# A change to a kernel

A Trainium2 kernel in Tile. Each change is traced through the code before it is run; then its result is given, and at the end why.

## The inputs

From the reference program:

~~~python
kernel_name = 'mk_perceiver_d2_seqx_r4_8e91da'
~~~

The reference program's inputs, by name, type and shape:

~~~text
x: float32 [32, 64, 256]
ctx_1024: float32 [32, 1601, 256]
mask_BxS2_ik0: int32 [32, 1601]
L0_xattn_wq: float32 [256, 256]
L0_xattn_bq: float32 [256]
L0_xattn_wk: float32 [256, 256]
L0_xattn_bk: float32 [256]
L0_xattn_wv: float32 [256, 256]
L0_xattn_bv: float32 [256]
L0_xattn_wo: float32 [256, 256]
L0_xattn_bo: float32 [256]
L0_attn_basis_q: float32 [32, 256]
L0_attn_phase_q: float32 [256, 32]
L0_attn_amp_q: float32 [256, 32]
L0_attn_basis_k: float32 [32, 256]
L0_attn_phase_k: float32 [256, 32]
L0_attn_amp_k: float32 [256, 32]
L0_attn_basis_v: float32 [32, 256]
L0_attn_phase_v: float32 [256, 32]
L0_attn_amp_v: float32 [256, 32]
L0_attn_basis_o: float32 [32, 256]
L0_attn_phase_o: float32 [256, 32]
L0_attn_amp_o: float32 [256, 32]
L0_ffn_Wg: float32 [256, 1]
L0_ffn_Wq: float32 [256, 256]
L0_ffn_Wk: float32 [256, 256]
L0_ffn_Wv: float32 [256, 256]
L0_ffn_Wo: float32 [256, 256]
L1_xattn_q_w: float32 [256, 256]
L1_xattn_q_b: float32 [256]
L1_xattn_k_w: float32 [256, 256]
L1_xattn_k_b: float32 [256]
L1_xattn_v_w: float32 [256, 256]
L1_xattn_v_b: float32 [256]
L1_attn_ln_gamma: float32 [256]
L1_attn_ln_beta: float32 [256]
L1_attn_w_qkv: float32 [256, 3072]
L1_attn_w_out: float32 [1024, 256]
L1_attn_log_temp: float32 [1]
L1_ffn_Wq: float32 [256, 512]
L1_ffn_bq: float32 [512]
L1_ffn_bn_gamma: float32 [64]
L1_ffn_bn_beta: float32 [64]
L1_ffn_sub_key0: float32 [32, 32]
L1_ffn_sub_key1: float32 [32, 32]
L1_ffn_expert_down: float32 [256, 256]
L1_ffn_expert_up: float32 [256, 256]
~~~

## The kernel

This version passes the check below. Parts that the changes do not touch are left out, as marked.

~~~python
import math
from contextlib import ExitStack
import concourse.bass as bass
import concourse.tile as tile
from concourse import bass_isa, mybir
from concourse._compat import with_exitstack
from concourse.masks import make_identity
F32 = mybir.dt.float32
F32R = mybir.dt.float32r
BF16 = mybir.dt.bfloat16
I32 = mybir.dt.int32
AF = mybir.ActivationFunctionType
ALU = mybir.AluOpType
AX = mybir.AxisListType
PSUM = bass.MemoryType.PSUM
DRAM = bass.MemoryType.DRAM
P = 128
NB, NQ, D = 32, 64, 256
NT = NB * NQ // P
NTOK = NB * NQ
NG = NB // 4
NK = 1601
NCH = (NK + P - 1) // P
NKP = NCH * P
NKE = NK + 1
KEYGROUPS = [(0, 3), (3, 3), (6, 3), (9, 2), (11, 2)]
KG = 3 * P
NATGROUPS = [(0, 401), (401, 400), (801, 400), (1201, 400)]
PARTS = (0, 0, 0, 1, 1, 2)
QPARTS = (0, 1, 2, 0, 1, 0)
NH = 32
INNER = 1024
MAGIC = 12582912.0
NEG = -1.0e30
class Kernel:
    def __init__(self, ctx, tc, ins, out):
# ... lines 37 to 39 left out
        self.const = ctx.enter_context(tc.tile_pool(name="const", bufs=1))
        self.X = self.const.tile([P, NT, D], F32, tag="X", name="X")
        self.ident = self.const.tile([P, P], F32, tag="ident", name="ident")
        make_identity(nc, self.ident)
        self.identb = self.const.tile([P, P], BF16, tag="identb", name="identb")
        nc.vector.tensor_copy(self.identb, self.ident)
        self.mhalf = self.const.tile([P, NT], F32, tag="mhalf", name="mhalf")
        nc.gpsimd.memset(self.mhalf, -0.5)
        self.sc = ctx.enter_context(tc.tile_pool(name="sa1_sc", bufs=1))
        keep = ctx.enter_context(tc.tile_pool(name="keep", bufs=1, space=DRAM))
        self.hd = keep.tile([P, NT, D], F32, tag="hd", name="hd")
        self.wid = keep.tile([2, P, 3 * INNER], BF16, tag="wid", name="wid")
        self.wod = keep.tile([P, 8, D], BF16, tag="wod", name="wod")
        self.mh = self.const.tile([P, NT], F32, tag="mh", name="mh")
    def evac(self, dst, src):
        self.flip ^= 1
        if self.flip:
            self.nc.scalar.copy(dst, src)
        else:
            self.nc.vector.tensor_copy(dst, src)
    def load_natural(self, dst, src):
        self.nc.sync.dma_start(dst, src.rearrange("(n p) m -> p n m", p=P))
    def load_cols(self, pool, src, n, name):
        t = pool.tile([P, n], F32, tag=name, name=name)
        with self.nc.allow_non_contiguous_dma(reason="a bias, once"):
            self.nc.sync.dma_start(t, src.rearrange("(n p) -> p n", p=P))
        return t
    def load_row(self, pool, src, n, name):
        t = pool.tile([P, n], F32, tag=name, name=name)
        self.nc.sync.dma_start(t, src.unsqueeze(0).to_broadcast([P, n]))
        return t
    def load_weight(self, pool, name):
        w = pool.tile([P, 2, D], F32, tag=name, name=name)
        self.load_natural(w, self.ins[name])
        return w
    def load_weight_T(self, pool, ps, name):
        raw = pool.tile([P, 2, D], F32, tag="wraw", name=f"raw_{name}", bufs=2)
        self.load_natural(raw, self.ins[name])
        w = pool.tile([P, 2, D], F32, tag=name, name=name)
        for ic in range(2):
            tp = ps.tile([P, 512], F32, tag="mm", name=f"tp_{name}_{ic}")
            for oc in range(2):
                self.nc.tensor.transpose(
                    tp[:, oc * P : (oc + 1) * P], raw[:, oc, ic * P : (ic + 1) * P], self.ident
                )
            self.evac(w[:, ic, :], tp[:, :D])
        return w
    def inv_sqrt(self, pool, var, eps, name):
        nc = self.nc
        shape = list(var.shape)
        v = pool.tile(shape, F32, tag="isq_v", name=f"{name}_v")
        y = pool.tile(shape, F32, tag="isq_y", name=f"{name}_y")
        t = pool.tile(shape, F32, tag="isq_t", name=f"{name}_t")
# ... lines 93 to 100 left out
    def norm_stats(self, pool, src, name):
        nc = self.nc
        st = pool.tile([P, NT, 6], F32, tag="ln_st", name=f"{name}_st")
        mv = pool.tile([P, NT, 2], F32, tag="ln_mv", name=f"{name}_mv")
        for t in range(NT):
            nc.vector.bn_stats(st[:, t, :], src[:, t, :])
            nc.vector.bn_aggr(mv[:, t, :], st[:, t, :])
        return mv, self.inv_sqrt(pool, mv[:, :, 1], 1e-5, name)
    def layernorm_T(self, pool, ps, dst, name):
        nc = self.nc
        mv, rstd = self.norm_stats(pool, self.X, name)
        for g in range(4):
            xn = pool.tile([P, 4, D], F32, tag="ln_xn", name=f"{name}_xn{g}", bufs=2)
# ... lines 114 to 119 left out
            for cc in range(2):
                tp = ps.tile([P, 512], F32, tag="mm", name=f"{name}_tp{g}_{cc}")
# ... lines 122 to 126 left out
    def project(self, ps, w, xT, col, n, name):
        t = ps.tile([P, 512], F32, tag="mm", name=name)
        for cc in range(2):
            self.nc.tensor.matmul(
                t[:, :n], w[:, cc, col : col + P], xT[:, cc, :], start=(cc == 0), stop=(cc == 1)
            )
        return t
    def rsqrt(self, pool, var, eps, name):
        nc = self.nc
        shape = list(var.shape)
        v = pool.tile(shape, F32, tag="rq_v", name=f"{name}_v")
        y = pool.tile(shape, F32, tag="rq_y", name=f"{name}_y")
        t = pool.tile(shape, F32, tag="rq_t", name=f"{name}_t")
# ... lines 140 to 146 left out
    def split_fp32r(self, pool, src, name, tag):
        nc = self.nc
        hi = pool.tile(list(src.shape), F32R, tag=f"{tag}_hi", name=f"{name}_hi")
        lo = pool.tile(list(src.shape), F32R, tag=f"{tag}_lo", name=f"{name}_lo")
        nc.vector.tensor_copy(hi, src)
        nc.vector.tensor_tensor(lo, src, hi.bitcast(F32), ALU.subtract)
        return hi, lo
    def cosine(self, pool, dst, ph, name, tags):
# ... lines 155 to 159 left out
        n = pool.tile(shape, F32, tag=tags[0], name=f"{name}_n")
        r = pool.tile(shape, F32, tag=tags[1], name=f"{name}_r")
# ... lines 162 to 169 left out
    WNAMES = (
# ... lines 171 to 173 left out
    def load_x(self, t, n):
        xin = self.ins["x"].rearrange("b q d -> (b q) d").rearrange("(t p) d -> p t d", p=P)
        self.nc.sync.dma_start(self.X[:, t : t + n, :], xin[:, t : t + n, :])
    def biases(self, wp, n, which):
        b = self.WNAMES[n][3]
        got = []
        for x in which:
            full = self.ins[b % x if n else b + x]
            if x == "v":
                got.append(self.load_row(wp, full, D, f"b{x}{n}"))
            else:
                got.append(self.load_cols(wp, full, 2, f"b{x}{n}"))
        return got
    def stream_setup(self, wp, bg, bank):
# ... lines 188 to 193 left out
        self.wT = wp.tile([P, D], F32, tag="wT", name="wT")
        self.woT = wp.tile([NH, D], F32, tag="woT", name="woT")
        self.basT = wp.tile([P, 2, P], F32, tag="basT", name="basT")
        ph = bg.tile([P, 2, 4 * NH], F32, tag="kz", name="ph")
        am = bg.tile([P, 2, 4 * NH], F32, tag="pT", name="am")
        bas = bg.tile([P, D], F32, tag="kT", name="bas")
# ... lines 200 to 207 left out
        self.own = wp.tile([P, 8], F32, tag="own", name="own")
# ... lines 209 to 211 left out
        self.blk = wp.tile([P, P], F32, tag="blk", name="blk")
# ... lines 213 to 215 left out
        self.blkb = wp.tile([P, P], BF16, tag="blkb", name="blkb")
        nc.vector.tensor_copy(self.blkb, self.blk)
        yield
        self.eye = wp.tile([P, NQ], F32, tag="eye", name="eye")
        nc.vector.tensor_tensor(self.eye, self.ident[:, :64], self.ident[:, 64:], ALU.add)
        tri = bg.tile([P, P], F32, tag="oT", name="tri")
# ... lines 222 to 226 left out
        self.tri = wp.tile([P, NQ], F32, tag="tri", name="tri64")
# ... lines 228 to 230 left out
        self.v2 = wp.tile([P, 4, 8, 32], F32, tag="v2", name="v2")
        nc.gpsimd.memset(self.v2, 0.0)
        nc.gpsimd.memset(self.v2[:, :, :, 16:17], 1.0)
        w = bg.tile([P, 2, 4 * NH], F32, tag="e", name="w_holo")
# ... lines 235 to 239 left out
        for oc in range(2):
# ... lines 241 to 244 left out
        for oc in range(2):
# ... lines 246 to 258 left out
        for c0 in (0, half):
            n = min(half, NK - c0)
            mi = bg.tile([NB, half], I32, tag="kz", name=f"mi{c0}")
# ... lines 262 to 264 left out
            mf = bg.tile([NB, half], BF16, tag="pT", name=f"mf{c0}")
# ... lines 266 to 268 left out
    def temperature(self):
        nc, sc = self.nc, self.sc
        lt = sc.tile([P, 1], F32, tag="lt", name="sa1_lt")
# ... lines 272 to 276 left out
        tr = sc.tile([P, 1], F32, tag="tr", name="sa1_tr")
        tg = sc.tile([P, 1], F32, tag="tg", name="sa1_tg")
# ... lines 279 to 286 left out
    def affine_grids(self, bg):
        nc = self.nc
        self.gb = []
        for i, x in enumerate(("gamma", "beta")):
# ... lines 291 to 296 left out
            m = self.sc.tile([P, 1], F32, tag="gb_m", name=f"sa1_{x}_m")
# ... lines 298 to 300 left out
            t = bg.tile([P, D], F32, tag="sp", name=f"sa1_{x}_t")
# ... lines 302 to 306 left out
    def weight_pieces(self, which):
        if which == "L1_attn_w_qkv":
            return [
                (self.ins[which][i * P : (i + 1) * P, c : c + 256], self.wid[i, :, c : c + 256])
                for i in range(2) for c in range(0, 3 * INNER, 256)
            ]
        return [
            (
                self.ins[which][i * P : (i + 1) * P, :], self.wod[:, i, :]
            )
            for i in range(8)
        ]
    def weight_max(self, bg, which, got):
        nc = self.nc
        for i, (src, _) in enumerate(self.weight_pieces(which)):
            shape = [P] + list(src.shape)[1:]
            w = bg.tile(shape, F32, tag="sp", name=f"{which}_a{i}")
# ... lines 324 to 331 left out
    def weight_grid(self, which, got):
        m = self.all_max(self.sc, got, f"{which}_am")
        yield
        self.wscale[which] = self.grid(self.sc, m, f"{which}_g")
        yield
    def weight_round(self, bg, which):
        nc = self.nc
        for i, (src, dst) in enumerate(self.weight_pieces(which)):
            shape = [P] + list(src.shape)[1:]
            w = bg.tile(shape, F32, tag="sp", name=f"{which}_b{i}")
# ... lines 342 to 344 left out
            r = bg.tile(shape, BF16, tag="spr", name=f"{which}_r{i}")
# ... lines 346 to 350 left out
    def twice_normed(self, small, bg, t):
        nc = self.nc
        h = bg.tile([P, D], F32, tag="sp", name=f"sa1_h{t}")
        for i, src in enumerate((self.X[:, t, :], h)):
            name = f"sa1_n{i}_{t}"
            st = small.tile([P, 2, 6], F32, tag="st", name=f"{name}_st")
            mv = small.tile([P, 2, 2], F32, tag="mv", name=f"{name}_mv")
# ... lines 358 to 371 left out
    def stream(self):
        nc, tc, ins = self.nc, self.tc, self.ins
        with ExitStack() as ctx:
            def pool(tag, bufs=1, **kw):
                return ctx.enter_context(tc.tile_pool(name=f"st_{tag}", bufs=bufs, **kw))
# ... lines 377 to 389 left out
            ps_t = pool("pst", 2, space=PSUM)
            ps_m = pool("psm", 2, space=PSUM)
            ps_a = pool("psa", 1, space=PSUM)
            ctx.enter_context(tc.manual_schedule())
            self.rows = dram.tile([NB, 3, NKP], BF16, tag="rows", name="rows")
            self.wscale = {}
            acc = ps_a.tile([P, 8, NQ], F32, tag="acc", name="acc")
            nc.vector.memset(acc, 0.0)
            def layer(b):
                return b // NB
            def nrows(b):
                return (96, 98) if layer(b) == 0 else (97, 99)
            def bank(name):
                return ps_m.tile([P, 512], F32, tag="mm", name=name)
            def normed(g, name):
                x = self.X[:, 2 * g : 2 * g + 2, :]
                st = small.tile([P, 2, 6], F32, tag="st", name=f"{name}_st{g}")
                mv = small.tile([P, 2, 2], F32, tag="mv", name=f"{name}_mv{g}")
                for t in range(2):
                    nc.vector.bn_stats(st[:, t, :], x[:, t, :])
                    nc.vector.bn_aggr(mv[:, t, :], st[:, t, :])
                rstd = self.rsqrt(small, mv[:, :, 1], 1e-5, f"{name}_rs{g}")
                yield
                xn = bg.tile([P, 2, D], F32, tag="xn", name=f"{name}_xn{g}")
                for t in range(2):
                    nc.vector.tensor_scalar(
                        xn[:, t, :], x[:, t, :], mv[:, t, 0:1], rstd[:, t : t + 1],
                        ALU.subtract, ALU.mult,
                    )
                yield
                tp = bank(f"{name}_xt{g}")
                for cc in range(2):
                    for t in range(2):
                        nc.tensor.transpose(
                            tp[:, (2 * cc + t) * P : (2 * cc + t + 1) * P],
                            xn[:, t, cc * P : (cc + 1) * P], self.ident,
                        )
                xT = bg.tile([P, 2, 2 * P], F32, tag="xT", name=f"{name}_xT{g}")
                nc.scalar.copy(xT, tp.rearrange("p (c n) -> p c n", c=2))
                yield
                return xT
            def project(dst, w, xT, name):
                t = bank(name).rearrange("p (c n) -> p c n", c=2)
                for oc in range(2):
                    for cc in range(2):
                        nc.tensor.matmul(
                            t[:, oc, :], w[:, cc, oc * P : (oc + 1) * P], xT[:, cc, :],
                            start=(cc == 0), stop=(cc == 1),
                        )
                return t
            qsts = {}
            def queries(n, g):
                name = f"xa{n}"
                if g == 0 and n == 1:
                    self.load_natural(self.wq, ins[self.WNAMES[n][0]])
                xT = yield from normed(g, name)
                qp = project(None, self.wq, xT, f"{name}_qp{g}")
                qf = bg.tile([P, 2, 2 * P], F32, tag="qf", name=f"{name}_qf{g}")
                for oc in range(2):
                    nc.vector.tensor_scalar(
                        qf[:, oc, :], qp[:, oc, :], self.bq[n][:, oc : oc + 1],
                        0.25 if n else 1.0, ALU.add, ALU.mult,
                    )
                yield
                qs = bg.tile([P, 3, 2, 2 * P], BF16, tag="e", name=f"{name}_qs{g}")
                nc.vector.tensor_copy(qs[:, 0], qf)
                nc.gpsimd.tensor_tensor(qf, qf, qs[:, 0], ALU.subtract)
                yield
                nc.vector.tensor_copy(qs[:, 1], qf)
                nc.gpsimd.tensor_tensor(qs[:, 2], qf, qs[:, 1], ALU.subtract)
                yield
                qd = dq.tile([3, D, 2 * P], BF16, tag="qd", name=f"{name}_qd{g}")
                nc.sync.dma_start(qd.rearrange("s (c p) n -> p s c n", p=P), qs)
                yield
                yield
                q = kq.tile([P, 16, 2 * P], BF16, tag="qst", name=f"{name}_qst{g}")
                for s, part in enumerate(QPARTS):
                    nc.sync.dma_start(
                        q[16 * s : 16 * s + 16], qd[part].rearrange("(h d) n -> d h n", d=16)
                    )
                if n == 1:
                    nc.gpsimd.memset(q[96:97], 1.0)
                qsts[NG * n + g] = q
                yield
            def heads_out(raw, name, f=""):
# ... lines 475 to 480 left out
                rs = small.tile([P, 16], F32, tag="rs", name=f"{name}_rc")
                nc.vector.reciprocal(rs, tp[:, :, 16])
                o = bg.tile([P, 16, 16], F32, tag=f + "o", name=f"{name}_o")
# ... lines 484 to 488 left out
            def flipped(o, name, f=""):
                tp = bank(f"{name}_oT").rearrange("p (c n) -> p c n", n=P)
                for c in range(2):
                    nc.tensor.transpose(tp[:, c, :], o[:, c * P : (c + 1) * P], self.ident)
                oT = bg.tile([P, 2, P], F32, tag=f + "oT", name=f"{name}_oTs")
                nc.scalar.copy(oT, tp[:, :2, :])
                yield
                return oT
            def finish(n, t):
                name = f"xa{n}_{t}"
                raw = bg.tile([P, 8, NQ], F32, tag="fraw", name=f"{name}_raw")
# ... lines 500 to 518 left out
            def attention(g, name, qT, kT, mask, out):
                def own_keys(t, c):
                    kz = bg.tile([P, 2, 8, NQ], F32, tag="kz", name=f"{name}_kz{g}_{t}_{c}")
                    for b in range(2):
                        nc.gpsimd.tensor_tensor(
                            kz[:, b],
                            kT[:, c, (2 * t + b) * NQ : (2 * t + b + 1) * NQ]
                            .unsqueeze(1).to_broadcast([P, 8, NQ]),
                            self.own.unsqueeze(2).to_broadcast([P, 8, NQ]), ALU.mult,
                        )
                        yield
                    return kz
                for t in range(2):
                    e = bg.tile([P, 2, 8, NQ], F32, tag="e", name=f"{name}_e{g}_{t}")
                    kz = yield from own_keys(t, 0)
                    for c in range(2):
# ... lines 535 to 548 left out
                        mx = small.tile([P, 8], F32, tag="mx8", name=f"{name}_mx{g}_{t}_{c}")
# ... lines 550 to 558 left out
                    pT = bg.tile([P, 8, P], F32, tag="pT", name=f"{name}_pT{g}_{t}")
# ... lines 560 to 580 left out
                    raw = bg.tile([P, 8, NQ], F32, tag="kz", name=f"{name}_raw{g}_{t}")
# ... lines 582 to 601 left out
            def self0(g):
# ... lines 603 to 609 left out
                rT = bg.tile([3 * NH, 2 * P], F32, tag="oT", name=f"sa0_rT{g}")
# ... lines 611 to 618 left out
                qT = bg.tile([P, 2, 2 * P], F32, tag="qf", name=f"sa0_qT{g}")
# ... lines 620 to 627 left out
                kT = bg.tile([P, 2, 2 * P], F32, tag="kT", name=f"sa0_kT{g}")
# ... lines 629 to 632 left out
                def out(t, oT):
# ... lines 634 to 639 left out
                    ro = bg.tile([NH, P], F32, tag="ro", name=f"sa0_rs{g}_{t}")
# ... lines 641 to 648 left out
            def ffn0(g):
# ... lines 650 to 657 left out
                def two(tag):
                    return small.tile([P, 2], F32, tag=f"ff_{tag}", name=f"ff0_{tag}{g}")
                def wide(tag, dt=F32):
                    return bg.tile([P, 2, NQ], dt, tag=f"ff_{tag}", name=f"ff0_{tag}{g}")
# ... lines 662 to 704 left out
                qT = bg.tile([P, 2, 2 * P], F32, tag="qf", name=f"ff0_qT{g}")
# ... lines 706 to 708 left out
                kT = bg.tile([P, 2, 2 * P], F32, tag="kT", name=f"ff0_kT{g}")
# ... lines 710 to 714 left out
                def out(t, oT):
                    ao = bank(f"ff0_ao{g}_{t}")
                    for c in range(2):
                        nc.tensor.matmul(
                            ao[:, :D], oT[:, c, :], self.wff[3][:, c, :],
                            start=(c == 0), stop=(c == 1),
                        )
                    x = self.X[:, 2 * g + t, :]
                    nc.vector.scalar_tensor_tensor(
                        x, ao[:, :D], gsel[:, t : t + 1], x, ALU.mult, ALU.add
                    )
                    yield
                yield from attention(g, "ff0", qT, kT, mask, out)
            def load(b, g):
                c0, n = KEYGROUPS[g]
                raw = inp.tile([P, 2, KG], F32, tag="raw", name=f"raw{b}_{g}")
                nc.sync.dma_start(
                    raw[:, :, : n * P],
                    ins["ctx_1024"][b % NB, :, c0 * P : (c0 + n) * P].rearrange(
                        "(c p) n -> p c n", p=P
                    ),
                )
                return raw
            def split(b, g, raw):
                n = KEYGROUPS[g][1] * P
                hi = inp.tile([P, 2, KG], F32R, tag="chi", name=f"chi{b}_{g}")
                lo = inp.tile([P, 2, KG], F32R, tag="clo", name=f"clo{b}_{g}")
                nc.vector.tensor_copy(hi[:, :, :n], raw[:, :, :n])
                nc.gpsimd.tensor_tensor(
                    lo[:, :, :n], raw[:, :, :n], hi[:, :, :n].bitcast(F32), ALU.subtract
                )
                return hi, lo
            kds, vs, ksts = {}, {}, {}
            seq = [(b, g) for b in range(2 * NB) for g in range(len(KEYGROUPS))]
            def weight(n, x):
                raw = inp.tile([P, 2, D], F32, tag="raw", name=f"wraw{n}_{x}")
                self.load_natural(raw, ins[self.WNAMES[n][x]])
                return raw
            def cut(raw, n, x):
                return self.split_fp32r(wp, raw, f"w{n}_{x}", f"w{x}")
            def projections():
# ... lines 756 to 760 left out
                for i, (b, g) in enumerate(seq):
                    c0, n = KEYGROUPS[g]
                    k0 = c0 * P
                    m = min(n * P, NKE - k0)
                    if b % NB == 0 and g == 0:
                        parts[i + 1] = split(*seq[i + 1], raws.pop(i + 1))
                        if b == 0:
# ... lines 768 to 771 left out
                    if g == 0:
                        kds[b] = dkv.tile([3, D, NKP], BF16, tag="kd", name=f"kd{b}")
                        vs[b] = []
                    v = vp_.tile(
                        [P, n, 16, 17], F32, tag=f"v{g}", name=f"v{b}_{g}", bufs=3 if g < 2 else 2
                    )
                    nc.gpsimd.memset(v[:, :, :, 16:17], 1.0)
                    vs[b] += [v[:, i0] for i0 in range(n)]
                    if i + 2 < len(seq):
                        raws[i + 2] = load(*seq[i + 2])
                    if i + 1 < len(seq) and i + 1 in raws:
                        parts[i + 1] = split(*seq[i + 1], raws.pop(i + 1))
                    hi, lo = parts.pop(i)
                    ks = work.tile([P, 3, 2, KG], BF16, tag="ks", name=f"ks{b}_{g}")
                    r = work.tile([P, 2, KG], F32, tag="kr", name=f"kr{b}_{g}", bufs=1)
                    bias = self.bk[layer(b)]
                    for oc in range(2):
                        kp = ps_m.tile([P, 512], F32, tag="mm", name=f"kp{b}_{g}_{oc}")
                        o = slice(oc * P, (oc + 1) * P)
                        j = 0
                        for cc in range(2):
                            for w, x in ((0, hi), (0, lo), (1, hi)):
                                nc.tensor.matmul(
                                    kp[:, :m], wk[w][:, cc, o], x[:, cc, :m],
                                    start=(j == 0), stop=(j == 5),
                                )
                                j += 1
                        nc.scalar.activation(
                            ks[:, 0, oc, :m], kp[:, :m], AF.Identity, bias=bias[:, oc : oc + 1]
                        )
                        nc.vector.scalar_tensor_tensor(
                            r[:, oc, :m], kp[:, :m], bias[:, oc : oc + 1], ks[:, 0, oc, :m],
                            ALU.add, ALU.subtract,
                        )
# ... lines 806 to 814 left out
                    for i0 in range(0, n, 2):
                        two = min(2, n - i0)
                        vp = ps_m.tile([P, 2, D], F32, tag="mm", name=f"vp{b}_{g}_{i0}")
                        for i1 in range(two):
                            o = slice((i0 + i1) * P, (i0 + i1 + 1) * P)
                            j = 0
                            for cc in range(2):
                                for x, w in ((hi, 0), (hi, 1), (lo, 0)):
                                    nc.tensor.matmul(
                                        vp[:, i1, :], x[:, cc, o], wv[w][:, cc, :],
                                        start=(j == 0), stop=(j == 5),
                                    )
                                    j += 1
                        nc.scalar.copy(
                            v[:, i0 : i0 + two, :, :16],
                            vp[:, :two, :].rearrange("p c (h d) -> p c h d", d=16),
                        )
                        yield 6 * two * D
            PER_BATCH = sum(
                12 * max(min(n * P, NKE - c0 * P), P) + 6 * D * n for c0, n in KEYGROUPS
            )
            def fetch(u):
                b, q4 = divmod(u, 4)
                first, NA = (1, 98) if layer(b) == 0 else (0, 99)
                k = kp_.tile([P, 4, NKE], BF16, tag="kst", name=f"kst{u}")
                for s, part in enumerate(PARTS):
                    nc.sync.dma_start(
                        k[16 * s : 16 * s + 16, :, :NK],
                        kds[b][part, 64 * q4 : 64 * q4 + 64, :NK].rearrange(
                            "(h d) n -> d h n", d=16
                        ),
                    )
                nc.sync.dma_start(
                    k[96:NA, :, :NK],
                    self.rows[b % NB, first:, :NK].unsqueeze(1).to_broadcast([NA - 96, 4, NK]),
                )
                ksts[u] = k
            def tokens(u):
                b, q4 = divmod(u, 4)
                return qsts[b // 4], 4 * q4, slice((b % 4) * NQ, (b % 4 + 1) * NQ)
            def maxima(u):
                q, h0, tok = tokens(u)
                k = ksts[u]
                NR, NA = nrows(u // 4)
                mx = small.tile([P, 2, 4], F32, tag="mx", name=f"mx{u}")
                for p in range(2):
                    for g, (k0, n) in enumerate(NATGROUPS):
                        sp = ps_n.tile([P, 512], F32, tag="sp", name=f"sp{u}_{p}_{g}")
                        for j in range(2):
                            nc.tensor.matmul(
                                sp[64 * j : 64 * j + 64, :n], q[:NR, h0 + 2 * p + j, tok],
                                k[:NR, 2 * p + j, k0 : k0 + n], start=True, stop=True,
                            )
                        nc.vector.tensor_reduce(mx[:, p, g : g + 1], sp[:, :n], AX.X, ALU.max)
                        yield
                neg = small.tile([P, 2], F32, tag="neg", name=f"neg{u}")
                mm = small.tile([P, 2, 3], BF16, tag="mm", name=f"mm{u}")
                nc.gpsimd.memset(mm[:, :, 0:1], 1.0)
                nc.vector.tensor_reduce(neg, mx, AX.X, ALU.max, negate=True)
                nc.vector.tensor_copy(mm[:, :, 1], neg)
                nc.vector.tensor_tensor(mm[:, :, 2], neg, mm[:, :, 1], ALU.subtract)
                yield
                rp = ps_t.tile([P, 512], F32, tag="tp", name=f"rp{u}")
                for p in range(2):
                    nc.tensor.matmul(
                        rp[96:NA, p * P : (p + 1) * P], mm[:, p, 99 - NA :], self.identb,
                        start=True, stop=True,
                    )
                nc.scalar.copy(
                    q[96:NA, h0 : h0 + 4, tok],
                    rp[96:NA, : 2 * P].rearrange("p (h n) -> p h n", n=NQ),
                )
                yield
            def probabilities(u, i):
                q, h0, tok = tokens(u)
                k = ksts[u]
                NA = nrows(u // 4)[1]
                two = min(2, NCH - 2 * i)
                m = min(P, NK - 2 * i * P)
                sp = ps_t.tile([P, 2, 4, NQ], F32, tag="tp", name=f"tp{u}_{i}")
# ... lines 895 to 901 left out
                e = pt.tile([P, 2, 4, NQ], F32, tag="e", name=f"e{u}_{i}")
                nc.scalar.activation(e[:m, :two], sp[:m, :two], AF.Exp)
                return e
            def weighted(u, i, e):
                b, q4 = divmod(u, 4)
                slot = 2 * q4 + b % 2
                v = vs[b]
                for c in range(2 * i, min(2 * i + 2, NCH)):
                    m = min(P, NK - c * P)
                    for h in range(4):
                        nc.tensor.matmul(
                            acc[32 * h : 32 * h + 17, slot, :], v[c][:m, 4 * q4 + h, :],
                            e[:m, c - 2 * i, h, :], start=(c == 0), stop=(c == NCH - 1),
                        )
            NU = 2 * NB * 4
            proj = projections()
            made = [0]
            def keys_values(target):
                while made[0] < target * PER_BATCH:
                    got = next(proj, None)
                    if got is None:
                        return
                    made[0] += got
            ends, spare, groups, current = [], [], [], []
            def prepare():
                yield from self.affine_grids(bg)
                for which, n in (("L1_attn_w_qkv", 24), ("L1_attn_w_out", 8)):
                    got = self.sc.tile([P, n], F32, tag=f"wm{n}", name=f"{which}_m")
                    yield from self.weight_max(bg, which, got)
                    yield from self.weight_grid(which, got)
                    yield from self.weight_round(bg, which)
                yield from self.temperature()
            def end_step():
                for queue in (ends, spare):
                    while queue:
                        n, t, steps = queue[0]
                        if next(steps, True) is None:
                            return
                        queue.pop(0)
                        if n == 1:
                            spare.append((2, t, self.twice_normed(small, bg, t)))
                        elif n == 0 and t % 2 == 1:
                            g = t // 2
                            groups.append((128 + 16 * g - 2, self0(g)))
                            groups.append((128 + 16 * g - 1, ffn0(g)))
            def group_step():
                while current or groups:
                    if not current:
                        groups.sort(key=lambda x: x[0])
                        current.append(groups.pop(0)[1])
                    if next(current[0], True) is None:
                        return
                    current.pop()
# ... lines 955 to 957 left out
            self.wq = wp.tile([P, 2, D], F32, tag="wq", name="wq")
            self.load_natural(self.wq, ins[self.WNAMES[0][0]])
            self.bq, self.bk, self.bv = self.biases(wp, 0, "q"), self.biases(wp, 0, "k"), []
            ones = bg.tile([NB, NKP], BF16, tag="e", name="ones")
# ... lines 962 to 966 left out
            steps = queries(0, 0)
            while made[0] < PER_BATCH:
                next(steps, None)
                made[0] += next(proj)
            for _ in steps:
                pass
            fetch(0)
            fetch(1)
            LEAD = 1.5
            keys_values(1.3)
            for _ in maxima(0):
                pass
            keys_values(LEAD)
            groups.append((15, self.stream_setup(wp, bg, bank)))
            late = []
            for u in range(NU):
                b, q4 = divmod(u, 4)
                if u == 132:
                    spare.append((2, 0, prepare()))
                if u % 16 == 1 and u + 15 < NU:
                    groups.append((u + 15, queries(*divmod((u + 15) // 16, NG))))
                if 2 <= u + 2 < NU and u + 2 not in ksts:
                    fetch(u + 2)
                nat = maxima(u + 1) if u + 1 < NU else iter(())
                for i in range(4):
                    now = []
# ... lines 993 to 996 left out
                    for done in late:
                        weighted(*done)
                        if done[1] == 6 and done[0] % 8 == 7:
                            n, t = divmod(done[0] // 8, NT)
                            ends.append((n, t, finish(n, t)))
# ... lines 1002 to 1004 left out
                    group_step()
                    keys_values(LEAD + (4 * u + i + 1) / 16.0)
# ... lines 1007 to 1011 left out
            ends.append((1, NT - 1, finish(1, NT - 1)))
            while ends or spare:
                end_step()
            assert not groups and not current
    def all_max(self, pool, cols, name):
        nc = self.nc
        part = pool.tile([P, 1], F32, tag="am_part", name=f"{name}_part")
        got = pool.tile([P, 1], F32, tag=name, name=name)
        nc.vector.tensor_reduce(part, cols, AX.X, ALU.max)
        nc.gpsimd.partition_all_reduce(got, part, P, bass_isa.ReduceOp.max)
        return got
    def grid(self, pool, m, name):
        nc = self.nc
        m2 = pool.tile([P, 1], F32, tag="gr_m", name=f"{name}_m")
        f = pool.tile([P, 1], F32, tag="gr_f", name=f"{name}_f")
        c = pool.tile([P, 1], F32, tag="gr_c", name=f"{name}_c")
        s = pool.tile([P, 1], F32, tag=f"{name}_s", name=f"{name}_s")
        inv = pool.tile([P, 1], F32, tag=f"{name}_i", name=f"{name}_i")
# ... lines 1030 to 1033 left out
        for _ in range(3):
# ... lines 1035 to 1038 left out
    def times(self, pool, a, b, name):
        t = pool.tile([P, 1], F32, tag=name, name=name)
        self.nc.vector.tensor_tensor(t, a, b, ALU.mult)
        return t
    def below(self, pool, k, name):
        c = pool.tile([P, 1], F32, tag=name, name=name)
        self.nc.vector.tensor_scalar(c, k, 1.0, 0.5, ALU.min, ALU.mult)
        self.nc.vector.tensor_scalar(c, c, -0.5, None, ALU.add)
        return c
    def floor_ints(self, pool, dst, x, k, c, name):
        nc = self.nc
        t = pool.tile(list(x.shape), F32, tag="fi_t", name=f"{name}_t")
        nc.scalar.activation(t, x, AF.Identity, bias=c, scale=k)
        nc.vector.tensor_scalar(dst, t, MAGIC, MAGIC, ALU.add, ALU.subtract)
    def floor_to(self, pool, dst, x, factor, name):
        nc = self.nc
        shape = list(x.shape)
        t = pool.tile(shape, F32, tag="fl_t", name=f"{name}_t")
        r = pool.tile(shape, BF16, tag="fl_r", name=f"{name}_r")
        g = pool.tile(shape, BF16, tag="fl_g", name=f"{name}_g")
        nc.vector.tensor_scalar(t, x, factor, MAGIC, ALU.mult, ALU.add)
        nc.vector.tensor_scalar(r, t, MAGIC, 127.0, ALU.subtract, ALU.min)
        nc.vector.scalar_tensor_tensor(g, x, factor, r, ALU.mult, ALU.is_lt)
        nc.gpsimd.tensor_tensor(dst, r, g, ALU.subtract)
    def round_to(self, pool, dst, x, factor, name):
        nc = self.nc
        t = pool.tile(list(x.shape), F32, tag="rd_t", name=f"{name}_t", bufs=2)
        nc.vector.tensor_scalar(t, x, factor, MAGIC, ALU.mult, ALU.add)
        nc.vector.tensor_scalar(dst, t, MAGIC, 127.0, ALU.subtract, ALU.min)
    def exact_exp(self, pool, x, name):
        nc = self.nc
        n = pool.tile([P, 1], F32, tag="ex_n", name=f"{name}_n")
        r = pool.tile([P, 1], F32, tag="ex_r", name=f"{name}_r")
        p = pool.tile([P, 1], F32, tag="ex_p", name=f"{name}_p")
        e = pool.tile([P, 1], I32, tag="ex_e", name=f"{name}_e")
# ... lines 1074 to 1084 left out
    def l1_self(self):
        nc, tc, ins = self.nc, self.tc, self.ins
        INNER = 1024
        with ExitStack() as ctx:
            sc = self.sc
            temp = self.temp
            keep = ctx.enter_context(tc.tile_pool(name="sa1_keep", bufs=1))
            wout = keep.tile([P, 8, D], BF16, tag="wout", name="sa1_wout")
            v2 = keep.tile([P, NB, 512], BF16, tag="v2", name="sa1_v2")
            rz = keep.tile([P, NT, 2, 8], F32, tag="rz", name="sa1_rz")
            negb = keep.tile([P, P], BF16, tag="negb", name="sa1_negb")
            nc.vector.tensor_scalar(negb, self.ident, -1.0, None, ALU.mult)
            late = ctx.enter_context(ExitStack())
            with ExitStack() as qk:
                with ExitStack() as hw:
                    hwp = hw.enter_context(tc.tile_pool(name="sa1_hw", bufs=1, side="right"))
                    hT = hwp.tile([P, 2, NTOK], BF16, tag="hT", name="sa1_hT")
                    wi = hwp.tile([P, 2, 3 * INNER], BF16, tag="wi", name="sa1_wi")
                    s_h, s_w, s_o = self.l1_grids(sc, hT, wi, wout)
                    qkp = qk.enter_context(tc.tile_pool(name="sa1_qk", bufs=1))
                    qT = qkp.tile([P, 8, NTOK], BF16, tag="qT", name="sa1_qT")
                    kT = qkp.tile([P, 8, NTOK], BF16, tag="kT", name="sa1_kT")
                    fl = hw.enter_context(tc.tile_pool(name="sa1_fl", bufs=3, side="right"))
                    ps = hw.enter_context(tc.tile_pool(name="sa1_ps", bufs=4, space=PSUM))
                    def qkv_T(oc, g, name):
                        t = ps.tile([P, 2, 512], F32, tag="mm", name=name)
                        for cc in range(2):
                            for i in range(2):
                                n = (2 * g + i) * 512
                                nc.tensor.matmul(
                                    t[:, i, :], wi[:, cc, oc * P : (oc + 1) * P],
                                    hT[:, cc, n : n + 512], start=(cc == 0), stop=(cc == 1),
                                )
                        return t
                    mx = sc.tile([P, 48], F32, tag="mxq", name="sa1_mxq")
# ... lines 1120 to 1139 left out
                    for b2 in range(NB // 2):
                        t = ps.tile([P, 2, 512], F32, tag="mm", name=f"sa1_v{b2}")
# ... lines 1142 to 1155 left out
                ep = late.enter_context(tc.tile_pool(name="sa1_e", bufs=1, side="right"))
                e = ep.tile([P, NT, 2, 8, NQ], F32, tag="e", name="sa1_e")
                fl = qk.enter_context(tc.tile_pool(name="sa1_fl2", bufs=2))
                ps = qk.enter_context(tc.tile_pool(name="sa1_ps2", bufs=4, space=PSUM))
                def dots(t, name):
                    d = ps.tile([P, 2, 8, NQ], F32, tag="mm", name=name)
                    for j in range(2):
                        r = slice(64 * j, 64 * j + 64)
                        for p in range(8):
                            for b2 in range(2):
                                n = (2 * t + b2) * NQ
                                nc.tensor.matmul(
                                    d[64 * b2 : 64 * b2 + 64, j, p, :], qT[r, p, n : n + NQ],
                                    kT[r, p, n : n + NQ], start=True, stop=True,
                                )
                    return d
                mx = sc.tile([P, NT], F32, tag="mxd", name="sa1_mxd")
# ... lines 1173 to 1183 left out
                for t in range(NT):
                    d = dots(t, f"sa1_dq{t}").rearrange("p j a k -> p (j a) k")
                    y = fl.tile([P, 16, NQ], F32, tag="y", name=f"sa1_y{t}")
                    r = fl.tile([P, 16, NQ], BF16, tag="r", name=f"sa1_r{t}")
                    g = fl.tile([P, 16, NQ], BF16, tag="g", name=f"sa1_g{t}")
                    f = fl.tile([P, 16, NQ], BF16, tag="f", name=f"sa1_f{t}")
                    top = fl.tile([P, 16], F32, tag="top", name=f"sa1_top{t}")
# ... lines 1191 to 1207 left out
            fl = ctx.enter_context(tc.tile_pool(name="sa1_fl3", bufs=2))
            mx = sc.tile([P, NT], F32, tag="mxo", name="sa1_mxo")
            with tc.tile_pool(name="sa1_pst", bufs=2, space=PSUM) as ps_t, tc.tile_pool(
                name="sa1_pso", bufs=2, space=PSUM
            ) as ps_o:
                for t in range(NT):
                    et = e[:, t].rearrange("p j a k -> p (j a) k")
                    x_ = fl.tile([P, 16, NQ], F32, tag="x", name=f"sa1_x{t}")
# ... lines 1216 to 1221 left out
                    r = fl.tile([P, 2, 4, P], BF16, tag="r", name=f"sa1_ra{t}")
                    g = fl.tile([P, 2, 4, P], BF16, tag="g", name=f"sa1_ga{t}")
# ... lines 1224 to 1228 left out
                    tp = ps_t.tile([P, 2, 4, P], F32, tag="tp", name=f"sa1_tp{t}")
# ... lines 1230 to 1238 left out
                    aT = fl.tile([P, 2, 4, P], BF16, tag="aT", name=f"sa1_aT{t}")
                    nc.scalar.copy(aT, tp)
                    ox = ps_o.tile([P, 2, 4, P], F32, tag="ox", name=f"sa1_ox{t}")
# ... lines 1242 to 1265 left out
            fop = ctx.enter_context(tc.tile_pool(name="sa1_fo", bufs=1))
            fo = fop.tile([P, NT, D], F32, tag="fo", name="sa1_fo")
            mf = sc.tile([P, NT // 2], F32, tag="mxf", name="sa1_mxf")
            with tc.tile_pool(name="sa1_psf", bufs=4, space=PSUM) as ps:
                for t2 in range(NT // 2):
                    fp = ps.tile([P, 2, D], F32, tag="mm", name=f"sa1_fp{t2}")
                    for i in range(2):
                        t = 2 * t2 + i
                        oi = fl.tile([P, 8, P], BF16, tag="oi", name=f"sa1_oi{t}")
# ... lines 1275 to 1293 left out
            for g in range(4):
                f = fl.tile([P, 4, D], BF16, tag="ff", name=f"sa1_ff{g}")
# ... lines 1296 to 1298 left out
    def l1_grids(self, sc, hT, wi, wout):
        nc, tc = self.nc, self.tc
        with ExitStack() as ctx:
            pool = ctx.enter_context(tc.tile_pool(name="sa1_g", bufs=1))
            fl = ctx.enter_context(tc.tile_pool(name="sa1_gf", bufs=2))
            ps = ctx.enter_context(tc.tile_pool(name="sa1_gps", bufs=4, space=PSUM))
            h = pool.tile([P, NT, D], F32, tag="h", name="sa1_h")
# ... lines 1306 to 1311 left out
            for g in range(8):
                hi = fl.tile([P, 2, D], BF16, tag="hi", name=f"sa1_hi{g}")
                self.floor_to(fl, hi, h[:, 2 * g : 2 * g + 2, :], i_h, f"sa1_fh{g}")
                for cc in range(2):
                    tp = ps.tile([P, 2, P], BF16, tag="tpb", name=f"sa1_ht{g}_{cc}")
# ... lines 1317 to 1325 left out
    def l1_ffn(self):
        nc, tc, ins = self.nc, self.tc, self.ins
        NE, NKEY, PAD = 256, 32, 36
        SENT, HIT = -1.0e30, 1.0e30
        with ExitStack() as ctx:
            one = ctx.enter_context(tc.tile_pool(name="pk_one", bufs=1))
            hT = one.tile([P, 2, NTOK], F32, tag="hT", name="pk_hT")
            qT = one.tile([P, 4, NTOK], F32, tag="qT", name="pk_qT")
            G = one.tile([P, NT, NE], F32, tag="G", name="pk_G")
            kbd = one.tile([P, P], F32, tag="kbd", name="pk_kbd")
            grp = one.tile([P, 4], F32, tag="grp", name="pk_grp")
            up = one.tile([P, 2, D], F32, tag="up", name="pk_up")
            self.load_natural(up, ins["L1_ffn_expert_up"])
            n2 = one.tile([P, NT, 16], F32, tag="n2", name="pk_n2")
# ... lines 1340 to 1342 left out
            with tc.tile_pool(name="pk_p", bufs=1) as pool, tc.tile_pool(
                name="pk_ps", bufs=4, space=PSUM
            ) as ps:
                wq = pool.tile([P, 2, 512], F32, tag="wq", name="pk_wq")
                self.load_natural(wq, ins["L1_ffn_Wq"])
                bq = self.load_cols(pool, ins["L1_ffn_bq"], 4, "pk_bq")
                gam = pool.tile([P, 1], F32, tag="gam", name="pk_gam")
                bet = pool.tile([P, 1], F32, tag="bet", name="pk_bet")
# ... lines 1351 to 1354 left out
                sk = pool.tile([P, NKEY], F32, tag="sk", name="pk_sk")
                for i in range(4):
                    nc.sync.dma_start(sk[32 * i : 32 * i + 32], ins[f"L1_ffn_sub_key{i % 2}"])
                sq = pool.tile([P, NKEY], F32, tag="sq", name="pk_sq")
                kn = pool.tile([P, 1], F32, tag="kn", name="pk_kn")
# ... lines 1360 to 1365 left out
                ks = pool.tile([P, 4, NKEY], F32, tag="ks", name="pk_ks")
                for i in range(4):
                    nc.vector.tensor_scalar(ks[:, i, :], sk, grp[:, i : i + 1], None, ALU.mult)
                tp = ps.tile([P, 512], F32, tag="mm", name="pk_kt")
# ... lines 1370 to 1372 left out
                st = pool.tile([P, 4, 4, 6], F32, tag="st", name="pk_st")
# ... lines 1374 to 1381 left out
                mv = pool.tile([P, 4, 2], F32, tag="mv", name="pk_mv")
                for c in range(4):
                    nc.vector.bn_aggr(mv[:, c, :], st[:, c].rearrange("p a b -> p (a b)"))
                av = pool.tile([P, 2, 64], F32, tag="av", name="pk_av")
# ... lines 1386 to 1391 left out
                t1 = pool.tile([P, 1], F32, tag="t1", name="pk_t1")
                mean = pool.tile([P, 1], F32, tag="mean", name="pk_mean")
                nc.vector.tensor_reduce(t1, mv[:, :, 0], AX.X, ALU.add)
                mp = ps.tile([P, 512], F32, tag="mm", name="pk_mp")
                nc.tensor.matmul(mp[:, :1], avf, t1, start=True, stop=True)
                nc.vector.tensor_copy(mean, mp[:, :1])
                dm = pool.tile([P, 4], F32, tag="dm", name="pk_dm")
# ... lines 1399 to 1402 left out
                vp = ps.tile([P, 512], F32, tag="mm", name="pk_vp")
                nc.tensor.matmul(vp[:, :1], avf, t1, start=True, stop=True)
                var = pool.tile([P, 1], F32, tag="var", name="pk_var")
# ... lines 1406 to 1408 left out
                for tg in range(4):
                    sl = slice(tg * 512, (tg + 1) * 512)
                    np_ = ps.tile([P, 4, 4, 4], F32, tag="mm", name=f"pk_np{tg}")
                    for c in range(4):
# ... lines 1413 to 1415 left out
                        q2 = pool.tile([P, 512], F32, tag="q2", name=f"pk_q2{tg}_{c}", bufs=2)
# ... lines 1417 to 1429 left out
                for t in range(NT):
                    gp = ps.tile([P, 512], F32, tag="mm", name=f"pk_gp{t}")
# ... lines 1432 to 1437 left out
            work = ctx.enter_context(tc.tile_pool(name="pk_w", bufs=2))
            ps_s = ctx.enter_context(tc.tile_pool(name="pk_pss", bufs=2, space=PSUM))
            ps_t = ctx.enter_context(tc.tile_pool(name="pk_pst", bufs=2, space=PSUM))
            ps_o = ctx.enter_context(tc.tile_pool(name="pk_pso", bufs=2, space=PSUM))
            outv = self.out.rearrange("b q d -> (b q) d").rearrange("(t p) d -> t p d", p=P)
            for t in range(NT):
                sp = ps_s.tile([P, 16, NKEY], F32, tag="sp", name=f"pk_sp{t}")
# ... lines 1445 to 1449 left out
                s = work.tile([P, 16, PAD], F32, tag="s", name=f"pk_s{t}")
# ... lines 1451 to 1455 left out
                m8 = work.tile([P, 16, 8], F32, tag="m8", name=f"pk_m8{t}")
# ... lines 1457 to 1459 left out
                hit = work.tile([P, 16, PAD], F32, tag="hit", name=f"pk_hit{t}")
                for g in range(16):
                    nc.vector.match_replace(hit[:, g, :], m8[:, g, :], s[:, g, :], HIT)
                w = work.tile([P, 16, NKEY], F32, tag="w", name=f"pk_wt{t}")
# ... lines 1464 to 1467 left out
                z = work.tile([P, 16], F32, tag="z", name=f"pk_z{t}")
# ... lines 1469 to 1473 left out
                pr = work.tile([P, 8, 8, NKEY], F32, tag="pr", name=f"pk_pr{t}")
# ... lines 1475 to 1479 left out
                we = work.tile([P, NE], F32, tag="we", name=f"pk_we{t}")
# ... lines 1481 to 1483 left out
                rest = work.tile([P, 1], F32, tag="rest", name=f"pk_rest{t}")
# ... lines 1485 to 1489 left out
                tp = ps_t.tile([P, 2, P], F32, tag="tp", name=f"pk_tp{t}")
                for ec in range(2):
                    nc.tensor.transpose(tp[:, ec, :], we[:, ec * P : (ec + 1) * P], self.ident)
                aT = work.tile([P, 2, P], F32, tag="aT", name=f"pk_aT{t}")
                nc.scalar.copy(aT, tp)
                op = ps_o.tile([P, 512], F32, tag="op", name=f"pk_op{t}")
# ... lines 1496 to 1499 left out
                y = work.tile([P, D], F32, tag="y", name=f"pk_y{t}")
                nc.vector.tensor_tensor(y, op[:, :D], self.X[:, t, :], ALU.add)
                nc.sync.dma_start(outv[t], y)
    def run(self):
        self.stream()
        self.l1_self()
        self.l1_ffn()
@with_exitstack
def kernel_body(ctx: ExitStack, tc: tile.TileContext, ins: dict, out: bass.AP):
    Kernel(ctx, tc, ins, out).run()
def kernel(**inputs):
# ... lines 1511 to 1515 left out
    for name, value in inputs.items():
# ... lines 1517 to 1523 left out
        ins[name] = nc.dram_tensor(
            f"in_{name}_dram", a.shape, mybir.dt.from_np(a.dtype), kind="ExternalInput"
        ).ap()
    out = nc.dram_tensor("out_0_dram", (NB, NQ, D), F32, kind="ExternalOutput").ap()
# ... lines 1528 to 1532 left out
~~~

## The check

Each version is built for the chip and then run in the instruction-level simulator with its race detector on. The run must end, and the outputs must be finite and agree with the reference within bounds. A version can fail by a data race, a semaphore race, a deadlock, NaN or inf, wrong values, a read of memory that it has not written, or a refusal by the build. The simulator fills memory that was never written with NaN and refuses most reads of bytes that still belong to an earlier tile. Tile gives a tile its slot at its first write; tiles of one tag take their slots in the order in which the code first writes them, while other ready work may be reordered; a deadlock over slots is found when the kernel is built. The race detector takes semaphore waits and drains, with what follows from them, as order. Queue order serves between TensorE's matmuls and transposes, except in the row-tile case below; on another engine it does not order a compute instruction's write after an earlier compute instruction's read, whatever the distance. It also counts as data races, when nothing orders them, two engines on one PSUM bank and 32-partition quadrant, reads included; two matmuls from different row tiles of one tiling mode into one bank and quadrant; and two Pool instructions in which different Q7 cores both read or both write the same 16 partitions, the cores being counted from each operand's start partition. A wait on an engine's compute instruction covers its earlier compute instructions. Most reads of SBUF or PSUM bytes last written under another tensor's name are refused, padding included.

## Change 1, to the kernel above

~~~diff
--- before.py
+++ after.py
@@ -399,7 +399,9 @@
                 return b // NB
             def nrows(b):
                 return (96, 98) if layer(b) == 0 else (97, 99)
+            banks = [0]
             def bank(name):
+                banks[0] += 1
                 return ps_m.tile([P, 512], F32, tag="mm", name=name)
             def normed(g, name):
                 x = self.X[:, 2 * g : 2 * g + 2, :]
@@ -786,7 +788,7 @@
                     r = work.tile([P, 2, KG], F32, tag="kr", name=f"kr{b}_{g}", bufs=1)
                     bias = self.bk[layer(b)]
                     for oc in range(2):
-                        kp = ps_m.tile([P, 512], F32, tag="mm", name=f"kp{b}_{g}_{oc}")
+                        kp = bank(f"kp{b}_{g}_{oc}")
                         o = slice(oc * P, (oc + 1) * P)
                         j = 0
                         for cc in range(2):
@@ -814,7 +816,7 @@
                     )
                     for i0 in range(0, n, 2):
                         two = min(2, n - i0)
-                        vp = ps_m.tile([P, 2, D], F32, tag="mm", name=f"vp{b}_{g}_{i0}")
+                        vp = bank(f"vp{b}_{g}_{i0}").rearrange("p (i d) -> p i d", i=2)
                         for i1 in range(two):
                             o = slice((i0 + i1) * P, (i0 + i1 + 1) * P)
                             j = 0
@@ -916,8 +918,10 @@
             NU = 2 * NB * 4
             proj = projections()
             made = [0]
-            def keys_values(target):
-                while made[0] < target * PER_BATCH:
+            def keys_values(target, slack=0.0):
+                while made[0] < target * PER_BATCH and (
+                    banks[0] < 2 or made[0] < (target - slack) * PER_BATCH
+                ):
                     got = next(proj, None)
                     if got is None:
                         return
@@ -1002,8 +1006,9 @@
                             next(ends[-1][2])
                     late = now
                     next(nat, None)
+                    banks[0] = 0
                     group_step()
-                    keys_values(LEAD + (4 * u + i + 1) / 16.0)
+                    keys_values(LEAD + (4 * u + i + 1) / 16.0, 0.3)
                     end_step()
                 for _ in nat:
                     pass
~~~

### Trace

**Step 1. Hunks in order.**
- Hunk 1: a Python list `banks = [0]`, incremented by each `bank()` call. The tile remains `[P, 512]` F32, pool `psm`, tag "mm", 2 slots.
- Hunk 2: `kp` now comes from `bank(...)`, with the same shape, tag and name.
- Hunk 3: `vp` comes from `bank(...)` and is viewed as `[P, 2, 256]`. It was a `[P, 2, D]` tile of the same tag.
- Hunk 4: `keys_values(target, slack=0.0)` gets a second loop condition using `banks[0] < 2` and `target - slack`.
- Hunk 5: `banks[0] = 0` before `group_step()`, and slack 0.3 in the main loop's call. This touches the issue times of the writes to `kds[b]` (DRAM), `vs[b]`, `ks`, `kr` and the tag "mm".

**Step 2. Is the new `vp` operand the same memory?** 512 F32 are 2048 bytes, one bank. `rearrange("p (i d) -> p i d", i=2)` gives d = 256 = D. `vp[:, i1, :]` is 256 contiguous columns, and `vp[:, :two, :].rearrange("p c (h d) -> p c h d", d=16)` splits 256 into 16 by 16. The matmul stays inside one bank, as the Trainium skill's PSUM page requires of a matmul output. Accumulation is still six matmuls with `start=(j == 0)`, the two halves run one after the other, and the columns are disjoint. This part is equal to the old one.

**Step 3. Names.** `bank` and `banks` are bound in `stream` before `projections` is first advanced. The tile names are unchanged and stay unique. `banks[0] += 1` mutates a list, so no scope error arises.

**Step 4. Calls without slack.** For `keys_values(1.3)` and `keys_values(LEAD)`, slack is 0, so the parenthesis becomes `banks[0] < 2 or made[0] < target * PER_BATCH`. Its second half is true whenever the first conjunct is. The behaviour is identical, and made is at least 1.5 batches at u = 0.

**Step 5. What does `fetch` need?** `fetch(u + 2)` runs at the head of iteration u and reads `kds[b][part, ..., :NK]` with b = (u+2)//4. All 1601 columns of batch b must have been produced in code order. For the first unit of batch b, u = 4b − 2. The last call before it is u = 4b − 3, i = 3: target = 1.5 + (4(4b−3)+4)/16 = 1.5 + b − 0.5 = b + 1. Before the change the loop ended only at `made >= (b+1) * PER_BATCH`, which is exactly batch b finished. The margin in target is zero. With slack 0.3 the enforced bound is only b + 0.7.

**Step 6. How much is missing at b + 0.7?** PER_BATCH = 12·(384·3 + 256 + 194) + 1536·13 = 19224 + 19968 = 39192. If each half of a K part yields 6·m (its yield is in left-out lines, though the sum fits PER_BATCH), the cumulative points are 2304, 4608, 7680, 9216, 11520, 13824, 16896, 18432, 20736, 23040, 26112, 27648, 29184, 30720, 33792, 34956, 36120, 39192. The bound 0.7 is 27434, so the loop may stop at 27648, before the K parts of groups 3 and 4. Those are the columns from 9·128 = 1152 to 1600 of `kd`.

**Step 7. Can the brake act without `group_step` using banks?** The counter starts at 0. A K part takes 2 banks, a V part 1. Each call needs 39192/16 = 2449.5 more. Near the end: target 34293 runs the first half of K of group 4 to 34956, target 36742 runs the second half to 36120 and the last V to 39192, and target 39192 finds it done. Zero group banks are therefore harmless.

**Step 8. With one bank per group step?** One projection part still runs per call, there being 13 parts in 16 calls. By hand for calls 1 to 16: 2304, 4608, 7680, 9216, 11520, 13824, 16896, 18432, 20736, 23040, 26112, 27648, 29184, 30720, 33792, 34956. Batch b is not complete at call 16. There is no call of reserve, so single-bank steps such as `normed`, `project` and `flipped` can break it.

**Step 9. With two banks in a group step?** Then `banks[0] < 2` is false at entry and nothing runs unless the lag exceeds 0.3 batch. Where the other group steps take no bank, one such step uses up the one call of reserve that step 7 leaves: blocked at call 14, K of group 4 runs at 15 and V at 16. Two blocked calls among the last ones leave a gap. With calls 14 and 15 blocked, call 16 runs K of group 4, reaches 36120 and stops with banks at 2; V is missing, and with it the store of that K part, which is traced after its yields. With 15 and 16 blocked after a lag, or 14, 15 and 16 blocked, K of group 4 is missing and `fetch` reads columns 1408 and up with no writer.

**Step 10. Do such steps occur?** `group_step` advances `stream_setup`, `queries`, `self0` and `ffn0`. Printed steps of `queries` take at most one bank each. In `attention`, `pT` of `[P, 8, P]` holds 1024 columns, two banks' worth of transposes per t, and its loops are left out, as are those of `stream_setup` and the projections of `self0` and `ffn0`. Whether yields part these banks is not printed. These generators run through layer 0 and meet the critical window once per batch, in some 60 batches with varying phase.

**Step 11. Would anything order or repair a late write?** Tile tracks accesses in traced order, so a `kd` write traced after the fetch becomes a write after read. The fetch takes what the DRAM holds there, old or never-written bytes. No assert guards this; `fetch` indexes `kds[b]`, which exists from g == 0. `vs[b]` is used only from u = 4b on, so the values have more room.

**Step 12. Slots of "mm".** Each projection tile is still written and evacuated before its yield, and the order among its users remains the code's order. The shifted interleaving makes no new cycle in the printed lines.

**Step 13. Weighing.** The PSUM view is sound. The fault candidate is the lost guarantee: `fetch` at u = 4b − 2 needs b + 1 batches, while the slack permits b + 0.7. It bites once group steps that take a bank cluster before that point, which the unseen lines make likely but not certain. The first sign would be a read of `kd` bytes not yet written under that tile. If enough group steps before that point take no bank, the version passes. The forecast is the unwritten read.

Verdict before the run: it reads memory that it has not written, or goes out of bounds (chance of passing: 36 in 100).

### Result

The version produced NaN or inf.

~~~text
NonfiniteError: kd28_28827 has 12352 nan elements, 12.054965646470956%
~~~

## Trying a fix

Steps 8 and 9 found this fault. The fetch of kd28 reads 64 rows by 1601 columns, 102464 elements; 12352 NaNs are 12.05 percent, or 64 times 193: columns 1408 to 1600, the K part of key group 4. At u = 110 the slack had let `made` stop short of 29 batches.

~~~diff
--- before.py
+++ after.py
@@ -991,4 +991,5 @@
                     groups.append((u + 15, queries(*divmod((u + 15) // 16, NG))))
                 if 2 <= u + 2 < NU and u + 2 not in ksts:
+                    keys_values((u + 2) // 4 + 1)
                     fetch(u + 2)
                 nat = maxima(u + 1) if u + 1 < NU else iter(())
~~~

With no slack, the call before each `fetch(u + 2)` ends at b + 1 whole batches, the bound the original had there, so every K column is traced before its read. The values are complete well before u = 4b too. The brake stays elsewhere. The new risk is the catch-up burst: up to 0.3 batch runs in a row through the two "mm" slots, but each part is evacuated before its yield. A bank held by a generator over a yield could still deadlock; that looks unlikely. Chance of passing: 88 in 100.

The patched version passed the check.

The run confirms that a full-target call before each `fetch` removes the unwritten read, and that the feared deadlock over "mm" slots did not arise; it was not run on a chip. The patch cures the fault. It gives up the brake only where a fetch would otherwise come before its batch is whole: there the missing parts run in one burst. That the `kd` stores precede the batch's last yield rests on left-out lines. The bound b + 1 is the original's only at the first fetch of each batch; before the other three its last calls had targets of b + 1.25, b + 1.5 and b + 1.75, which those fetches do not need.

## Why change 1 failed

A producer paced by a target must have finished, in code order, whatever the next consumer reads. The rule comes from the code. Before the change, the last call ahead of `fetch(u + 2)` at u = 110 had target 1.5 + (4·109 + 4)/16 = 29 with no slack, which finished the batch exactly.

A chip would be harmed: by the code, the fetch precedes the write in program order, so those keys would be whatever the DRAM held (not run).

The trace in hindsight. The forecast of an unwritten read names the fault; only the category differs, since the run reports NaN. Steps 5, 6 and 8 decided it. The recounted cumulative points and the sixteen-call list hold, each half of a K part being a step of its own. Step 10 mixes two spans: `NB` gives layer 0 only 32 batches, while "some 60" fits the deadlines in `groups`, which reach u = 240 in layer 1. Step 10 also rested on left-out lines for group steps with two or more banks; the NaN settles that the brake did act before batch 28's fetch, and the patched version, which leaves the brake in the main loop, passes. Step 11 left open whether old or never-written bytes would be read; the run met NaN.

To carry over. When a change lets a producer loop lag behind its target, compute what the last call before each consumer still guarantees, in whole parts. If that no longer covers what the consumer reads, the missing parts must be produced before the read, for example by a call without slack. Here the slack of 0.3 batch was larger than the last parts: a slack smaller than the last V part alone, 3072 of 39192, would still have forced the whole batch.
